# A change to a kernel

A Trainium2 kernel in raw Bass. Each change is traced through the code before it is run; then its result is given, and at the end why.

## The kernel

This version passes the check below. Parts that the changes do not touch are left out, as marked.

~~~python
import concourse.bass as bass
from concourse import mybir
from contextlib import ExitStack
F32 = mybir.dt.float32
F32R = mybir.dt.float32r
F16 = mybir.dt.float16
I32 = mybir.dt.int32
U32 = mybir.dt.uint32
ALU = mybir.AluOpType
ACT = mybir.ActivationFunctionType
AX = mybir.AxisListType
class Tally:
    def __init__(self, sem):
        self.sem, self.n, self.off = sem, 0, 0
    def mark(self, ins):
        ins.then_inc(self.sem, 1)
        self.n += 1
        return self.n + self.off
    def now(self):
        return self.n + self.off
def program(nc, x, src, dst, rel, ln_w, w_rel, w_root, conv_b, wo, rw, rb, w1, b1, w2, b2, sw1, sb1, sw2, sb2, out):
    N, D = x.shape
    E = src.shape[0]
    R, _, F = w_rel.shape
    NE, _, HID = w1.shape
    NS = sw1.shape[0]
    NX = NE + NS
    P = 128
    T = -(-N // P)
    rows = [min(P, N - t * P) for t in range(T)]
    KD = D // P
    KH = HID // P
    NP = 628
# ... lines 34 to 41 left out
    KEYS = R * N
    WK = 126
    WD = WK // R
    NW = -(-KEYS // WK)
# ... lines 46 to 48 left out
    FK = 96
    KF = -(-F // FK)
    frows = [min(FK, F - k * FK) for k in range(KF)]
    DH = D // 2
    TOPK = 2
    NT = (TOPK * N + NE * (P - 1)) // P
# ... lines 55 to 58 left out
    with ctx:
        def sb(name, shape, dt=F32):
            return ctx.enter_context(nc.sbuf_tensor(name, shape, dt))
        def sem(name):
            return ctx.enter_context(nc.semaphore(name))
        xt = sb("xt", [P, 2, KD, NP], F32R)
        y_acc = sb("y_acc", [P, T, D])
        ident = sb("ident", [P, P])
        W_REL, W_ROOT, W_O = R * KD * F, KD * F, KF * D
        UNIT = KD * HID
        assert UNIT == KH * D
        arena_r = sb("arena_r", [P, 2 * (W_ROOT + W_REL + KF * P)], F32R)
        def cut(at, n):
            return arena_r[:, at:at + n]
        rel_at = 2 * W_ROOT
        yt_at = rel_at + 2 * W_REL
        wo_at = yt_at - 2 * W_O
        ht_at = 4 * UNIT
        assert wo_at >= rel_at and ht_at + 4 * KH * NP <= yt_at
        root_hl = [cut(i * W_ROOT, W_ROOT).rearrange("p (k f) -> p k f", k=KD) for i in range(2)]
        rel_hl = [cut(rel_at + i * W_REL, W_REL).rearrange("p (r k f) -> p r k f", r=R, k=KD) for i in range(2)]
        wo_hl = [cut(wo_at + i * W_O, W_O).rearrange("p (k n) -> p k n", k=KF) for i in range(2)]
# ... lines 81 to 90 stand in the diff
        dst_i, rel_i = (big[0:G, 5 * D + i * EG:5 * D + (i + 1) * EG].bitcast(I32) for i in range(2))
        assert 5 * D + 2 * EG <= big.shape[1]
        lnw_row = big[:, 4 * D:5 * D]
        a_t = big[:, 0:T * R * ND].rearrange("p (s r d) -> p s r d", s=T, r=R)
# ... lines 95 to 97 left out
        assert 2 * UNIT == 4 * D
        SLOT = KD * F
        raw = sb("raw", [P, 2 * SLOT])
        slot = [raw[:, i * SLOT:(i + 1) * SLOT] for i in range(2)]
# ... lines 102 to 111 stand in the diff
        h_at = {0: SLOT - 2 * R * HF, 1: SLOT - R * HF, 2: 0, 3: SLOT, 4: SLOT + R * HF}
        assert T == len(h_at) and 3 * R * HF <= SLOT and SLOT - 2 * R * HF >= D
        h_rel = [raw[:, h_at[t]:h_at[t] + R * HF].rearrange("p (r f) -> p r f", r=R) for t in range(T)]
        work = sb("work", [P, 2 * D])
# ... lines 116 to 122 left out
        key_dif = work[0:CE, dif_at:dif_at + CG * WK // 2].bitcast(F16).rearrange("p (c k) -> p c k", c=CG)
        assert dif_at + CG * WK // 2 <= 2 * D
        x3 = [work[:, i * D:(i + 1) * D] for i in range(2)]
        y_out = [work[:, i * D:(i + 1) * D] for i in range(2)]
# ... lines 127 to 136 stand in the diff
        bias_row = sb("bias_row", [P, F])
# ... lines 138 to 145 stand in the diff
        rstd = sb("rstd", [P, T])
        minus_half = sb("minus_half", [P, 1])
        rstd_1 = sb("rstd_1", [P, T])
# ... lines 149 to 164 left out
        gd = sb("gd", [P, T])
        ge = sb("ge", [P, T])
        gs = sb("gs", [P, T])
# ... lines 168 to 174 stand in the diff
        before = sb("before", [P, P], F16)
        iota_p = sb("iota_p", [P, P], F16)
        iota_t = sb("iota_t", [P, NT])
        ones_f = sb("ones_f", [P, NT])
# ... lines 179 to 181 left out
        til_end = sb("til_end", [P, NE])
        til_at = sb("til_at", [P, NE])
        place = sb("place", [P, T, NE])
        place_2 = sb("place_2", [P, 2, T, NE])
        at_f = sb("at_f", [P, 2, T])
# ... lines 187 to 196 stand in the diff
        tok_i = sb("tok_i", [P, NT], I32)
        ps = [ctx.enter_context(nc.psum_tensor(f"ps{i}", [P, 2, 512], F32)) for i in range(4)]
        def ps_rows(n):
# ... lines 200 to 202 left out
        s_lnw = sem("s_lnw")
        s_convb = sem("s_convb")
# ... lines 205 to 210 stand in the diff
        s_lo = sem("s_lo")
        s_v = sem("s_v")
# ... lines 213 to 232 left out
        s_c = sem("s_c")
# ... lines 234 to 248 left out
        s_b1t = sem("s_b1t")
        s_bt = sem("s_bt")
# ... lines 251 to 262 left out
        s_tok = sem("s_tok")
        s_idx = sem("s_idx")
        s_tab = sem("s_tab")
        s_w = sem("s_w")
        s_wt = sem("s_wt")
        s_wts = sem("s_wts")
        f_h = sem("f_h")
        f_g = sem("f_g")
        f_m = sem("f_m")
        f_hi = sem("f_hi")
# ... lines 273 to 279 stand in the diff
        s_cg = [sem(f"s_cg{i}") for i in range(NCG)]
# ... lines 281 to 290 stand in the diff
        f_acc = sem("f_acc")
        s_out = sem("s_out")
        NG = 5
        U_SW1, U_SW2 = NG, NG + NS
        block = ctx.enter_context(nc.Block())
        @block.sync
        def _(sp):
            def load_x(t):
                for at, n in row_parts(rows[t]):
                    sp.dma_start(y_acc[at:at + n, t, :], x[t * P + at:t * P + at + n, :]).then_inc(s_x[t], 16)
            def raw_free(n):
                if not isinstance(n, int) or n >= 2:
                    sp.wait_ge(s_lo, n - 1)
            load_x(0)
            load_x(1)
            sp.dma_start(lnw_row, ln_w.rearrange("(a n) -> a n", a=1).to_broadcast([P, D])).then_inc(s_lnw, 16)
# ... lines 307 to 311 left out
            sp.dma_start(bias_row[:, :], conv_b.rearrange("(a n) -> a n", a=1).to_broadcast([P, F])).then_inc(s_convb, 16)
# ... lines 313 to 315 left out
            sp.dma_start(wo_raw[0], wo[0:2 * FK, :].rearrange("(k p) n -> p k n", p=FK)).then_inc(s_wo[0], 16)
            for at, n in row_parts(frows[2]):
# ... lines 318 to 326 stand in the diff
                    sp.dma_start(xrow[t * P + at:t * P + at + n, :], x3[t % 2][at:at + n, :]).then_inc(s_x3d[t % 2], 16)
            def load_sw1(e):
                sp.dma_start(slot[1 - e][:, 0:UNIT].rearrange("p (k n) -> p k n", k=KD),
                             sw1[e].rearrange("(k p) n -> p k n", p=P)).then_inc(s_raw[1 - e], 16)
            def load_sw2(e):
                if e >= 1:
                    sp.wait_ge(s_lo, U_SW2 + e)
                sp.dma_start(sw2_raw.rearrange("p (k n) -> p k n", k=KH),
                             sw2[e].rearrange("(k p) n -> p k n", p=P)).then_inc(s_sw2, 16)
            keep_x3(0)
            keep_x3(1)
            sp.wait_ge(s_slot1, 1)
            load_sw1(0)
# ... lines 340 to 350 stand in the diff
                new = sp.value_load(tab[0:1, 1, i:i + 1], min_val=0, max_val=1)
                ring = sp.value_load(tab[0:1, 2, i:i + 1], min_val=0, max_val=1)
                if i >= 2:
                    sp.wait_ge(r_u, i - 1)
# ... lines 355 to 368 stand in the diff
                    load_sw2(1)
            for t in range(T):
                sp.wait_ge(f_acc, 4 * t + 4)
# ... lines 372 to 378 stand in the diff
                     (kf2(slot[1], KD), rel_hl[0][:, 1], rel_hl[1][:, 1]),
                     (kf2(slot[0], KD), root_hl[0], root_hl[1]),
                     (wo_raw[0], wo_hl[0][0:FK, 0:2], wo_hl[1][0:FK, 0:2]),
                     (wo_raw[1], wo_hl[0][0:frows[2], 2], wo_hl[1][0:frows[2], 2])]
        def unit_lo(eng, n):
            raw_v, hi_v, lo_v = gnn_units[n]
            eng.wait_ge(s_hi, n + 1)
            eng.tensor_tensor(lo_v, raw_v, hi_v.bitcast(F32), ALU.subtract).then_inc(s_lo, 1)
# ... lines 387 to 397 left out
        def _(pool):
            k = Tally(s_const)
            k.mark(pool.memset(ident[:, :], 0.0))
            k.mark(pool.iota(iota, [[1, NW * WK]], base=0, channel_multiplier=0,
                             allow_small_or_imprecise_dtypes=True))
            k.mark(pool.iota(first_key[:, :], [[0, 1]], base=0, channel_multiplier=WK,
                             allow_small_or_imprecise_dtypes=True))
            k.mark(pool.iota(last_key[:, :], [[0, 1]], base=WK - 1, channel_multiplier=WK,
                             allow_small_or_imprecise_dtypes=True))
            k.mark(pool.iota(down, [[-1, G]], base=G, channel_multiplier=0,
                             allow_small_or_imprecise_dtypes=True))
            k.mark(pool.iota(up, [[1, G]], base=1, channel_multiplier=0,
                             allow_small_or_imprecise_dtypes=True))
            k.mark(pool.iota(e_idx[:, :], [[1, NE]], base=0, channel_multiplier=0,
                             allow_small_or_imprecise_dtypes=True))
# ... lines 413 to 419 left out
            k.mark(pool.iota(iota_p[:, :], [[1, P]], base=0, channel_multiplier=0,
                             allow_small_or_imprecise_dtypes=True))
            k.mark(pool.iota(iota_t[:, :], [[1, NT]], base=0, channel_multiplier=0,
# ... lines 423 to 428 stand in the diff
            pool.wait_ge(s_const, 1)
            k.mark(pool.affine_select(out=ident[:, :], in_=ident[:, :], compare_op=ALU.not_equal, fill=1.0,
                                      base=0, pattern=[[-1, P]], channel_multiplier=1))
            assert k.n == N_CONST
            own = Tally(s_p)
            pool.wait_ge(s_const, N_CONST)
            def row_scale(t, n):
# ... lines 436 to 444 left out
                pool.tensor_scalar(nmr[0:r, t:t + 1], mv[0:r, t, 0:1], rstd[0:r, t:t + 1], -1.0,
                                   ALU.mult, ALU.mult).then_inc(s_ln, 1)
            row_scale(0, 0)
            for t in range(T):
# ... lines 449 to 452 left out
                own.mark(pool.tensor_scalar(rms[0:r, t:t + 1], sumsq[0:r, t:t + 1], 1.0 / D, 1e-6,
                                            ALU.mult, ALU.add))
                pool.wait_ge(s_p, own.n)
# ... lines 456 to 465 stand in the diff
                                   ALU.mult, ALU.add).then_inc(s_xh, 1)
            for t in range(T):
# ... lines 468 to 470 left out
            pool.wait_ge(s_idx, 1)
# ... lines 472 to 477 left out
            pool.wait_ge(r_u, NT)
            for i in range(2):
                pool.wait_ge(s_yd[i], 16 * len(range(i, NT, 2)))
# ... lines 481 to 497 left out
        def agg_views(t):
            bank = ps[2 + t % 2][0:rows[t]]
            cut = 512 - (F + 1)
# ... lines 501 to 506 left out
        @block.scalar
        def _(act):
# ... lines 509 to 516 stand in the diff
                               ps_rows(n)[:, :, 0:rows[t]], ACT.Copy).then_inc(s_xhi, 1)
            def unit_hi(n):
# ... lines 519 to 524 left out
                act.activation(hi_v, raw_v, ACT.Copy).then_inc(s_hi, 1)
            def h_out(t):
                act.wait_ge(s_h, t + 1)
                act.wait_ge(s_lo, 3)
                act.activation(h_rel[t][0:rows[t], :, 0:F], ps[h_bank(t)][0:rows[t], :, 0:F], ACT.Copy).then_inc(s_hs, 1)
            for s in range(T + 1):
                if s < T:
# ... lines 532 to 536 left out
                    v.mark(act.activation(h0[t % 2][0:r, :], y_acc[0:r, t, :], ACT.Identity,
                                          bias=nmr[0:r, t:t + 1], scale=rstd[0:r, t:t + 1]))
# ... lines 539 to 547 left out
                if s == T - 1:
                    act.wait_ge(s_win, 1)
# ... lines 550 to 556 stand in the diff
                with act.Fori(0, number) as j:
                    group = group_of(first, j)
                    for h in range(2):
                        act.wait_ge(s_eq[h], before + j + 1)
                        for c in (2 * h, 2 * h + 1):
                            ins = act.activation(key_dif[:, c, :], iota[0:CE, w * WK:(w + 1) * WK], ACT.Identity,
                                                 bias=key_t[:, c, bass.ds(group, 1)], scale=-1.0)
                        ins.then_inc(s_dif[h], 1)
            def window_out(w):
                u = w % 2
                act.wait_ge(s_c, w + 1)
# ... lines 568 to 570 left out
                act.activation(a_t[:, T - 1, :, w * WD:(w + 1) * WD],
                               ps[u][:, 1, 0:WK].rearrange("p (d r) -> p r d", r=R), ACT.Copy).then_inc(s_at, 1)
                for t in tiles_done(w):
                    h_out(t)
            for w in range(NW):
# ... lines 576 to 585 left out
                if w == NW - 2:
                    act.wait_ge(s_small, 32)
                    act.activation(rw_hl[:, :, 0, :], rw_sb[:, :, :], ACT.Copy).then_inc(s_rw, 1)
            window_out(NW - 1)
            def split_hi(e, second):
                raw_v, hi_v, _ = unit_views(e, second)
                if second:
                    act.wait_ge(s_sw2, 16 * (e + 1))
                else:
                    act.wait_ge(s_raw[1 - e], 16 * (2 + (e == 1)))
                act.activation(hi_v, raw_v, ACT.Copy).then_inc(s_hi, 1)
            def rows_out(t):
# ... lines 598 to 602 left out
                act.activation(x3[t % 2][0:r, :], y_acc[0:r, t, :], ACT.Identity,
                               bias=nmr[0:r, t:t + 1], scale=rstd[0:r, t:t + 1]).then_inc(s_x3, 1)
# ... lines 605 to 631 left out
            act.activation(g_t.rearrange("p (a n) -> p a n", a=2), ps[0][0:2 * NE, :, 0:NL],
                           ACT.Copy).then_inc(s_gts, 1)
            act.wait_ge(s_gd, 1)
            act.activation(ge[:, :], gd[:, :], ACT.Exp).then_inc(s_ge, 1)
            def hidden(q):
                act.wait_ge(f_h, q + 1)
                if q < 2:
                    act.wait_ge(s_x3d[q], 16 * sum(len(row_parts(rows[t])) for t in range(q, T, 2)))
# ... lines 640 to 648 stand in the diff
            def rows_t_out(i):
                act.wait_ge(r_t, i + 1)
                act.activation(xg_t, ps[2][:, :, :].rearrange("p a n -> p (a n)"), ACT.Copy).then_inc(r_x, 1)
# ... lines 652 to 679 stand in the diff
            def step(ins):
                v.mark(ins)
                dve.wait_ge(s_v, v.n)
            dve.wait_ge(s_const, N_CONST)
            def stats(t, n, ready, value):
# ... lines 685 to 688 left out
                dve.wait_ge(s_v, v.n)
                dve.bn_aggr(mv[0:r, t, :], st[0:r, :, :]).then_inc(s_mv, 1)
                dve.wait_ge(s_mv, n + 1)
            def split_rows_lo(t, n):
                dve.wait_ge(s_xhi, n + 1)
                cols = slice(t * P, t * P + rows[t])
                dve.tensor_tensor(xt[:, 1, :, cols], ps_rows(n)[:, :, 0:rows[t]],
                                  xt[:, 0, :, cols].bitcast(F32), ALU.subtract).then_inc(s_xlo, 1)
# ... lines 697 to 717 left out
            dve.tensor_copy(kmm_b[:, :, :], kmm[:, :].rearrange("p (a b) -> p a b", b=1)
                            .to_broadcast([G, 2, NW])).then_inc(s_kf, 1)
            stats(1, 1, s_x[1], 16)
            for s in range(1, T + 2):
# ... lines 722 to 726 left out
                if 0 <= t < T:
# ... lines 728 to 731 left out
                    dve.scalar_tensor_tensor(xn[t % 2][0:r, :], h0[t % 2][0:r, :], rms[0:r, t:t + 1],
                                             lnw_row[0:r, :], ALU.mult, ALU.mult).then_inc(s_n, 1)
# ... lines 734 to 764 left out
            def split_lo(e, second):
                raw_v, hi_v, lo_v = unit_views(e, second)
                dve.wait_ge(s_hi, (U_SW2 if second else U_SW1) + e + 1)
                dve.tensor_tensor(lo_v, raw_v, hi_v.bitcast(F32), ALU.subtract).then_inc(s_lo, 1)
            dve.wait_ge(s_convb, 16)
            for s in range(T + 2):
                t = s - 1
                if 0 <= t < T:
                    dve.wait_ge(s_yhi, t + 1)
                    for k in range(KF):
                        f, r = frows[k], rows[t]
                        ins = dve.tensor_tensor(yt_hl[1][0:f, k, 0:r], ps[2 + t % 2][0:f, 1, k * P:k * P + r],
# ... lines 777 to 805 left out
                if 0 <= t < T:
# ... lines 807 to 809 left out
                    dve.tensor_tensor(y_acc[0:r, t, :], y_acc[0:r, t, :],
                                      ps[0][0:r, :, :].rearrange("p a n -> p (a n)"), ALU.add).then_inc(s_x2, 1)
# ... lines 812 to 815 left out
            for n in range(2):
# ... lines 817 to 821 left out
                dve.wait_ge(s_v, v.n)
            for t in range(T):
                v.mark(dve.max(top[:, t, :], gate[:, t, :]))
            dve.wait_ge(s_v, v.n)
            for t in range(T):
                v.mark(dve.max_index(top_i[:, t, :], top[:, t, :], gate[:, t, :]))
            dve.wait_ge(s_v, v.n)
# ... lines 829 to 833 left out
            dve.tensor_tensor(mask[:, :, :], one_hot[:, 0], one_hot[:, 1], ALU.add).then_inc(s_mask, 1)
            dve.tensor_tensor(gd[:, :], top[:, :, 1], top[:, :, 0], ALU.subtract).then_inc(s_gd, 1)
# ... lines 836 to 857 left out
            for j in range(2):
                ins = dve.tensor_tensor(hot_hi[:, j * T:(j + 1) * T, :], hot_hi[:, j * T:(j + 1) * T, :],
                                        token[:, :].rearrange("p (t a) -> p t a", a=1).to_broadcast([P, T, NT]),
# ... lines 861 to 880 stand in the diff
            def hidden_lo(q):
                dve.wait_ge(f_hi, q + 1)
                dve.tensor_tensor(ht_hl[1][:, q, :], g_sb[q % 2], ht_hl[0][:, q, :].bitcast(F32),
                                  ALU.subtract).then_inc(f_lo, 1)
            for q in range(2):
# ... lines 886 to 891 stand in the diff
            step(dve.tensor_tensor(pr[:, 1, :], pr[:, 0, :], ge[:, :], ALU.mult))
# ... lines 893 to 910 stand in the diff
                    dve.wait_ge(s_yd[i % 2], 16 * (i // 2))
# ... lines 912 to 926 stand in the diff
                dve.wait_ge(s_cg[k % NCG], 16 * (k // NCG + 1))
                dve.wait_ge(f_acc, 2 * k)
                dve.scalar_tensor_tensor(y_acc[0:r, t, :], cg[k % NCG][0:r, :], pr[0:r, j, t:t + 1], y_acc[0:r, t, :],
                                         ALU.mult, ALU.add).then_inc(f_acc, 1)
            def add_block(b):
# ... lines 932 to 934 left out
                dve.tensor_tensor(y_acc[0:rows[t], t, h * DH:(h + 1) * DH], y_acc[0:rows[t], t, h * DH:(h + 1) * DH],
                                  ps[2 + b % 4 // 2][0:rows[t], b % 2, :], ALU.add).then_inc(f_acc, 1)
# ... lines 937 to 940 left out
        def _(pe):
            def hilo(out_ap, parts, start=True, stop=True):
                n = 3 * len(parts)
                k = 0
                for (lh, ll), (rh, rl) in parts:
                    for a, b in ((lh, rh), (lh, rl), (ll, rh)):
                        ins = pe.matmul(out_ap, a, b, start=start and k == 0, stop=stop and k == n - 1)
                        k += 1
                return ins
            for used in (*s_used, *s_eq):
                pe.sem_inc(used, 1)
            pe.wait_ge(s_const, N_CONST)
            pe.wait_ge(s_kf, 1)
            for n, v in enumerate((key_f, src_f)):
                for j in range(CG):
                    c = (CG * n + j) * G
                    pe.transpose(ps[2][0:CE, 0, c:c + G], v[:, j * CE:(j + 1) * CE], ident[0:G, 0:G])
            for n in range(2):
                ins = pe.matmul(ps[3][0:NW, 0, n * G:(n + 1) * G], kmm_b[:, n, :], ident[0:G, 0:G],
# ... lines 960 to 966 stand in the diff
                    pe.wait_ge(s_xlo, n - 1 if n < T else n)
                for k in range(KD):
# ... lines 969 to 982 left out
            for t in range(2, T):
# ... lines 984 to 986 left out
                if t >= 3:
                    pe.wait_ge(s_xlo, t - 2)
                    if t == 3:
                        pe.wait_ge(s_win, 1)
                        pe.wait_ge(s_lo, R)
                    else:
                        pe.wait_ge(s_b1t, 1)
# ... lines 994 to 1009 left out
            def window_counts(w, window):
# ... lines 1011 to 1026 left out
                at = 0
                for part in range(H_PARTS):
# ... lines 1029 to 1033 left out
                    at = end
# ... lines 1035 to 1079 left out
            def up_half(e, m, a):
                return hilo(hidden_bank(KH * e + m)[:, a, 0:NL],
                            [((sw1_hl[e][0][:, k, m * P:(m + 1) * P], sw1_hl[e][1][:, k, m * P:(m + 1) * P]),
                              (xt[:, 0, k, a * NL:(a + 1) * NL], xt[:, 1, k, a * NL:(a + 1) * NL]))
                             for k in range(KD)])
            pe.wait_ge(s_lo, 3)
            pe.wait_ge(s_at, NW)
# ... lines 1087 to 1117 left out
            pe.wait_ge(s_lo, U_SW1 + 1)
# ... lines 1119 to 1129 left out
            up_half(0, 0, 1).then_inc(f_h, 1)
            pe.wait_ge(s_gts, 1)
            for t in range(T):
                ins = pe.transpose(ps[1][0:rows[t], 0, 2 * t * NE:2 * (t + 1) * NE],
# ... lines 1134 to 1142 stand in the diff
                last = min(t, T - 1)
                for s in range(last + 1):
# ... lines 1145 to 1158 stand in the diff
                if i >= 1:
                    pe.wait_ge(r_x, i)
                for k in range(KD):
                    ins = pe.transpose(ps_rows(None)[:, k, :], xg[i % 2][:, k * P:(k + 1) * P], ident[:, :])
                ins.then_inc(r_t, 1)
# ... lines 1164 to 1215 stand in the diff
            pe.wait_ge(f_lo, 2 * KH)
            pe.wait_ge(f_g, 4)
            for b in range(2 * T):
# ... lines 1219 to 1222 left out
                    pe.wait_ge(f_acc, 2 * (b - 4) + 2)
                hilo(o, [((ht_hl[0][:, KH * e + m, cols], ht_hl[1][:, KH * e + m, cols]),
                          (sw2_hl[e][0][:, m, h * DH:(h + 1) * DH], sw2_hl[e][1][:, m, h * DH:(h + 1) * DH]))
# ... lines 1226 to 1233 stand in the diff
       "L0_gnn_wo_weight", "L0_ffn_rW", "L0_ffn_rb", "L0_ffn_W1", "L0_ffn_b1", "L0_ffn_W2", "L0_ffn_b2",
       "L0_ffn_sW1", "L0_ffn_sb1", "L0_ffn_sW2", "L0_ffn_sb2"]
# ... lines 1236 to 1248 left out
~~~

## The check

Each version is built for the chip and then run in the instruction-level simulator with its race detector on. The run must end, and the outputs must be finite and agree with the reference within bounds. A version can fail by a data race, a semaphore race, a deadlock, NaN or inf, wrong values, a read of memory that it has not written, or a refusal by the build. The simulator fills memory that was never written with NaN and refuses most reads of bytes that still belong to an earlier tile.

## Change 1, to the kernel above

~~~diff
--- before.py
+++ after.py
@@ -81,10 +81,20 @@
         yt_hl = [cut(yt_at + i * KF * P, KF * P).rearrange("p (k n) -> p k n", k=KF) for i in range(2)]
         sw1_hl = [[cut((2 * e + i) * UNIT, UNIT).rearrange("p (k n) -> p k n", k=KD) for i in range(2)]
                   for e in range(NS)]
-        sw2_hl = [[xt[:, i].rearrange("p k n -> p (k n)")[:, e * UNIT:(e + 1) * UNIT]
+        xt_flat = xt[:, :, :, :].rearrange("p a k n -> p (a k n)")
+        sw2_hl = [[xt_flat[:, (2 * e + i) * UNIT:(2 * e + i + 1) * UNIT]
                    .rearrange("p (k n) -> p k n", k=KH) for i in range(2)] for e in range(NS)]
+        B_GAP = 32
+        KB = 2 * B_GAP + NX
+        b2_hl = xt_flat[0:KB, 2 * NS * UNIT:2 * NS * UNIT + D]
+        w_t = xt_flat[0:KB, 2 * NS * UNIT + D:2 * NS * UNIT + D + NP]
         ht_hl = [cut(ht_at + i * 2 * KH * NP, 2 * KH * NP).rearrange("p (q n) -> p q n", q=2 * KH) for i in range(2)]
-        assert 2 * UNIT <= KD * NP
+        assert 2 * NS * UNIT + D + NP <= 2 * KD * NP
+        hh_at = ht_at + 4 * KH * NP
+        assert hh_at + 4 * HID <= yt_at + 2 * KF * P
+        hh = [[cut(hh_at + (2 * b + i) * HID, HID).rearrange("p (m n) -> p m n", m=KH) for i in range(2)]
+              for b in range(2)]
+        w2_hl = [[cut((2 * b + i) * UNIT, UNIT).rearrange("p (k n) -> p k n", k=KH) for i in range(2)] for b in range(2)]
         big = sb("big", [P, max(T * R * ND, 6 * D)])
         h0 = [big[:, i * D:(i + 1) * D] for i in range(2)]
         xn = [big[:, (2 + i) * D:(3 + i) * D] for i in range(2)]
@@ -102,10 +112,11 @@
         tile = sb("tile", [P, KF * D])
         wo_raw = [tile[0:FK, 0:2 * D].rearrange("p (k n) -> p k n", k=2), tile[0:frows[2], 2 * D:3 * D]]
         xg_t = tile[:, 0:D]
-        h_in = [tile[:, D + i * HID:D + (i + 1) * HID] for i in range(2)]
-        h_t = [tile[:, D + (2 + i) * HID:D + (3 + i) * HID] for i in range(2)]
-        b1_bc = [tile[:, D + (4 + i) * HID:D + (5 + i) * HID] for i in range(2)]
+        h_act = [tile[:, D + i * HID:D + (i + 1) * HID].rearrange("p (m n) -> p m n", m=KH) for i in range(2)]
         sw2_raw = sb("sw2_raw", [P, UNIT])[:, :]
+        h_in_at = D + 2 * HID + T * (P + NT)
+        h_in = [tile[:, h_in_at + i * HID:h_in_at + (i + 1) * HID] for i in range(2)]
+        assert h_in_at + 2 * HID <= KF * D
         xrow = nc.dram_tensor("xrow", [N, D], F32).ap()
         yrow = nc.dram_tensor("yrow", [NT * P, D], F32).ap()
         HF = F + 2
@@ -127,10 +138,9 @@
         g_sb = [work[:, i * NP:(i + 1) * NP] for i in range(2)]
         late = sb("late", [P, D])
         iota = late[:, 0:NW * WK // 2].bitcast(F16)
-        b2_sb = late[0:NX, :]
+        b2_raw = late[0:KB, :]
         mid = sb("mid", [P, 3 * F])
         z_sb, m_sb, e_sb = (mid[:, i * F:(i + 1) * F] for i in range(3))
-        w_t = mid[0:NX, 0:NP]
         g_t = mid[0:2 * NE, 0:NP]
         key_t = mid[0:CE, 0:CG * G].rearrange("p (j g) -> p j g", j=CG)
         src_t = mid[0:CE, CG * G:2 * CG * G].rearrange("p (j g) -> p j g", j=CG)
@@ -138,8 +148,10 @@
         rw_sb = sb("rw_sb", [P, KD, NE])
         rw_hl = sb("rw_hl", [P, KD, 2, NE], F32R)
         rb_row = sb("rb_row", [P, NE])
-        b1_rows = sb("b1_rows", [NX * KH, P])
-        b1_t = sb("b1_t", [P, NX * KH])
+        b1_rows = sb("b1_rows", [NS * KH, P])
+        b1_t = sb("b1_t", [P, NS * KH])
+        b1_sb = sb("b1_sb", [NE, HID])
+        b1_tile = sb("b1_tile", [P, KH, NT])
         zeros = sb("zeros", [1, 512], F16)
         st = sb("st", [P, 2, 6])
         mv = sb("mv", [P, T, 2])
@@ -168,7 +180,8 @@
         pr = sb("pr", [P, 2, T])
         hot = sb("hot", [P, 2, T, NE])
         e_idx = sb("e_idx", [P, NE])
-        w_sb = sb("w_sb", [P, T, NX])
+        w_sb = sb("w_sb", [P, T, KB])
+        w_hi = sb("w_hi", [P, T, NX], F32R)
         one_hot = sb("one_hot", [P, 2, T, NE])
         mask = sb("mask", [P, T, NE], F16)
         ones_h = sb("ones_h", [P, P], F16)
@@ -187,10 +200,13 @@
         at_i = sb("at_i", [P, 2, T], I32)
         at_hi = sb("at_hi", [P, 2, T], I32)
         at_lo = sb("at_lo", [P, 2, T], I32)
-        hot_lo = sb("hot_lo", [P, 2 * T, P], F16)
-        hot_hi = sb("hot_hi", [P, 2 * T, NT], F16)
-        is_past = sb("is_past", [1, NT, NE])
-        til_e = sb("til_e", [1, NT])
+        hot_lo = tile[:, D + 2 * HID:D + 2 * HID + T * P].bitcast(F16).rearrange("p (c n) -> p c n", c=2 * T)
+        hot_hi = tile[:, D + 2 * HID + T * P:D + 2 * HID + T * (P + NT)].bitcast(F16).rearrange("p (c n) -> p c n", c=2 * T)
+        is_past = sb("is_past", [NE, NT, NE])
+        til_e = sb("til_e", [NE, NT])
+        til_hot = sb("til_hot", [NE, NT])
+        e_row = sb("e_row", [NE, 1])
+        til_kept = sb("til_kept", [1, NT])
         til_new = sb("til_new", [1, NT])
         til_run = sb("til_run", [1, NT])
         tab = sb("tab", [1, 3, NT], I32)
@@ -205,6 +221,12 @@
         s_small = sem("s_small")
         s_b1 = sem("s_b1")
         s_b2 = sem("s_b2")
+        s_z = sem("s_zero")
+        s_b2hi = sem("s_btwohi")
+        s_b2lo = sem("s_btwolo")
+        s_eh = sem("s_tilehot")
+        s_bg = sem("s_bgather")
+        s_sp = [sem(f"s_spec{i}") for i in range(2)]
         s_raw = [sem(f"s_raw{i}") for i in range(2)]
         s_const = sem("s_const")
         s_hi = sem("s_hi")
@@ -273,7 +295,6 @@
         f_lo = sem("f_lo")
         s_w1 = [sem(f"s_wone{i}") for i in range(2)]
         s_w2 = [sem(f"s_wtwo{i}") for i in range(2)]
-        s_bb = [sem(f"s_bb{i}") for i in range(2)]
         s_sw2 = sem("s_stwo")
         s_xg = [sem(f"s_xg{i}") for i in range(2)]
         s_yd = [sem(f"s_yrow{i}") for i in range(2)]
@@ -281,10 +302,13 @@
         r_t = sem("r_t")
         r_x = sem("r_x")
         r_u = sem("r_u")
-        r_b = sem("r_b")
+        r_c = sem("r_c")
+        r_h = sem("r_h")
         r_g = sem("r_g")
-        r_h = sem("r_h")
-        r_ht = sem("r_ht")
+        r_hi = sem("r_hi")
+        r_lo = sem("r_lo")
+        r_w2hi = sem("r_wtwohi")
+        r_w2lo = sem("r_wtwolo")
         r_d = sem("r_d")
         r_y = sem("r_y")
         f_y = sem("f_y")
@@ -318,9 +342,10 @@
                 sp.dma_start(wo_raw[1][at:at + n], wo[2 * FK + at:2 * FK + at + n, :]).then_inc(s_wo[1], 16)
             sp.dma_start(rw_sb[:, :, :], rw.rearrange("(k p) e -> p k e", p=P)).then_inc(s_small, 16)
             sp.dma_start(rb_row[:, :], rb.rearrange("(a n) -> a n", a=1).to_broadcast([P, NE])).then_inc(s_small, 16)
-            sp.wait_ge(s_c, NW)
-            sp.dma_start(b2_sb[0:NE, :], b2).then_inc(s_b2, 16)
-            sp.dma_start(b2_sb[NE:NX, :], sb2).then_inc(s_b2, 16)
+            sp.wait_ge(s_z, 1)
+            for part in range(3):
+                sp.dma_start(b2_raw[part * B_GAP:part * B_GAP + NE, :], b2).then_inc(s_b2, 16)
+                sp.dma_start(b2_raw[part * B_GAP + NE:part * B_GAP + NX, :], sb2).then_inc(s_b2, 16)
             def keep_x3(t):
                 sp.wait_ge(s_x3, t + 1)
                 for at, n in row_parts(rows[t]):
@@ -340,11 +365,23 @@
             keep_x3(2)
             sp.wait_ge(s_agg, T)
             load_sw1(1)
-            for t in range(3, T):
-                keep_x3(t)
-            load_sw2(0)
             w1v = w1.rearrange("e (k p) n -> e p k n", p=P)
             w2v = w2.rearrange("e (k p) n -> e p k n", p=P)
+            def load_first_w1(e):
+                sp.dma_start(big[:, e * UNIT:(e + 1) * UNIT].rearrange("p (k n) -> p k n", k=KD), w1v[e]) \
+                    .then_inc(s_sp[e], 16)
+            def load_first_w2(e):
+                sp.wait_ge(s_lo, U_SW1 + NS - e)
+                sp.dma_start(slot[e][:, 0:UNIT].rearrange("p (k n) -> p k n", k=KH), w2v[e]).then_inc(s_sp[e], 16)
+            load_first_w1(0)
+            keep_x3(3)
+            load_first_w1(1)
+            load_first_w2(1)
+            keep_x3(4)
+            load_sw2(0)
+            load_first_w2(0)
+            for e in range(2):
+                sp.wait_ge(s_sp[e], 32)
             sp.wait_ge(s_tab, 1)
             for i in range(NT):
                 e = sp.value_load(tab[0:1, 0, i:i + 1], min_val=0, max_val=NE - 1)
@@ -355,14 +392,7 @@
                 sp.dma_start(big[:, bass.ds(ring * UNIT, UNIT)].rearrange("p (k n) -> p k n", k=KD),
                              w1v[bass.ds(e, 1)].rearrange("e p k n -> (e p) k n"), cond=new).then_inc(s_w1[i % 2], 16)
                 if i >= 2:
-                    sp.wait_ge(r_b, i - 1)
-                else:
-                    sp.wait_ge(s_lo, NG)
-                sp.dma_start(b1_bc[i % 2], b1[bass.ds(e, 1), :].to_broadcast([P, HID])).then_inc(s_bb[i % 2], 16)
-                if i >= 2:
-                    sp.wait_ge(r_d, i - 1)
-                else:
-                    sp.wait_ge(s_lo, U_SW1 + NS)
+                    sp.wait_ge(r_w2lo, i - 1)
                 sp.dma_start(raw[:, bass.ds(ring * SLOT, UNIT)].rearrange("p (k n) -> p k n", k=KH),
                              w2v[bass.ds(e, 1)].rearrange("e p k n -> (e p) k n"), cond=new).then_inc(s_w2[i % 2], 16)
                 if i == 5:
@@ -372,7 +402,7 @@
                 for at, n in row_parts(rows[t]):
                     sp.dma_start(out[t * P + at:t * P + at + n, :], y_acc[at:at + n, t, :]).then_inc(s_out, 16)
             sp.wait_ge(s_out, 16 * sum(len(row_parts(r)) for r in rows))
-        N_CONST = 19
+        N_CONST = 21
         def kf2(v, n):
             return v.rearrange("p (k n) -> p k n", k=n)
         gnn_units = [(kf2(slot[0], KD), rel_hl[0][:, 0], rel_hl[1][:, 0]),
@@ -423,6 +453,9 @@
                              allow_small_or_imprecise_dtypes=True))
             k.mark(pool.iota(token[:, :], [[P, T]], base=0, channel_multiplier=1,
                              allow_small_or_imprecise_dtypes=True))
+            k.mark(pool.iota(e_row[:, :], [[0, 1]], base=0, channel_multiplier=1,
+                             allow_small_or_imprecise_dtypes=True))
+            k.mark(pool.memset(w_sb[:, :, :], 0.0))
             pool.wait_ge(s_const, 14)
             k.mark(pool.affine_select(out=before[:, :], in_=before[:, :], compare_op=ALU.is_ge, fill=0.0,
                                       base=-1, pattern=[[1, P]], channel_multiplier=-1))
@@ -456,10 +489,14 @@
                 pool.tensor_tensor(rms[0:r, t:t + 1], rms[0:r, t:t + 1], minus_half[0:r, :],
                                    ALU.pow).then_inc(s_rms, 1)
             pool.wait_ge(s_lo, 2)
-            for n in range(2, NG):
-                unit_lo(pool, n)
+            unit_lo(pool, 2)
+            pool.wait_ge(s_lo, 3)
             for t in range(T):
                 pool.memset(h_rel[t][:, :, F:HF], 1.0).then_inc(s_ones, 1)
+            for n in range(3, NG):
+                unit_lo(pool, n)
+            pool.wait_ge(s_c, NW)
+            pool.memset(late[:, :], 0.0).then_inc(s_z, 1)
             for t in range(T):
                 r = rows[t]
                 pool.tensor_scalar(y_acc[0:r, t, :], y_acc[0:r, t, :], rstd_1[0:r, t:t + 1], nmr[0:r, t:t + 1],
@@ -509,8 +546,8 @@
             v = Tally(s_a)
             for to, frm in ((dst_i, dst), (rel_i, rel), (src_i, src)):
                 act.dma_start(to, frm.rearrange("(p e) -> p e", e=EG)).then_inc(s_edge, 16)
-            act.dma_start(b1_rows[0:NE * KH, :], b1.rearrange("e (m p) -> (e m) p", p=P)).then_inc(s_b1, 16)
-            act.dma_start(b1_rows[NE * KH:NX * KH, :], sb1.rearrange("e (m p) -> (e m) p", p=P)).then_inc(s_b1, 16)
+            act.dma_start(b1_rows[:, :], sb1.rearrange("e (m p) -> (e m) p", p=P)).then_inc(s_b1, 16)
+            act.dma_start(b1_sb[:, :], b1).then_inc(s_b1, 16)
             def split_rows(t, n):
                 act.wait_ge(s_xr, n + 1)
                 act.activation(xt[:, 0, :, t * P:t * P + rows[t]],
@@ -550,7 +587,7 @@
                     window_next = next_regs(act, -1)
                 if s == 2:
                     act.wait_ge(s_bt, 1)
-                    act.activation(b1_t[:, :], ps[2][:, 1, 0:NX * KH], ACT.Copy).then_inc(s_b1t, 1)
+                    act.activation(b1_t[:, :], ps[2][:, 1, 0:NS * KH], ACT.Copy).then_inc(s_b1t, 1)
             act.wait_ge(s_n, T)
             def window_difs(w, window):
                 first, number, before = window
@@ -640,9 +677,8 @@
                     act.wait_ge(s_xr, 2 * T)
                 else:
                     act.wait_ge(f_lo, q - 1)
-                col = NE * KH + q
                 act.activation(g_sb[q % 2].rearrange("p (a n) -> p a n", a=2), hidden_bank(q)[:, :, 0:NL],
-                               ACT.Gelu, bias=b1_t[:, col:col + 1]).then_inc(f_g, 1)
+                               ACT.Gelu, bias=b1_t[:, q:q + 1]).then_inc(f_g, 1)
             def hidden_hi(q):
                 act.wait_ge(f_m, q + 1)
                 act.activation(ht_hl[0][:, q, :], g_sb[q % 2], ACT.Copy).then_inc(f_hi, 1)
@@ -652,28 +688,58 @@
             def store_y(i):
                 act.wait_ge(r_y, i + 1)
                 act.dma_start(yrow[i * P:(i + 1) * P, :], y_out[i % 2]).then_inc(s_yd[i % 2], 16)
+            def tile_gelu(i):
+                act.wait_ge(r_h, i + 1)
+                if i == 0:
+                    act.wait_ge(s_bg, 1)
+                elif i >= 2:
+                    act.wait_ge(r_lo, i - 1)
+                for m in range(KH):
+                    ins = act.activation(h_act[i % 2][:, m, :], ps[3][:, i % 2, m * P:(m + 1) * P], ACT.Gelu,
+                                         bias=b1_tile[:, m, i:i + 1])
+                ins.then_inc(r_g, 1)
+                if i >= 2:
+                    act.wait_ge(r_d, i - 1)
+                act.wait_ge(r_g, i + 1)
+                act.activation(hh[i % 2][0], h_act[i % 2], ACT.Copy).then_inc(r_hi, 1)
+            def ring_of(i):
+                return act.value_load(tab[0:1, 2, i:i + 1], min_val=0, max_val=1)
+            def w2_hi(i, ring):
+                act.wait_ge(s_w2[i % 2], 16 * (i // 2 + 1))
+                if i >= 2:
+                    act.wait_ge(r_d, i - 1)
+                act.activation(w2_hl[i % 2][0], raw[:, bass.ds(ring * SLOT, UNIT)].rearrange("p (k n) -> p k n", k=KH),
+                               ACT.Copy).then_inc(r_w2hi, 1)
             hidden(0)
             hidden(1)
             hidden_hi(0)
             hidden_hi(1)
             hidden(2)
+            act.wait_ge(s_tab, 1)
+            rings = [ring_of(0), ring_of(1)]
+            w2_hi(0, rings[0])
             hidden(3)
             act.wait_ge(s_lo, NG)
             rows_t_out(0)
             hidden_hi(2)
             hidden_hi(3)
+            w2_hi(1, rings[1])
+            rows_t_out(1)
+            tile_gelu(0)
             for i in range(NT):
-                act.wait_ge(r_b, i + 1)
-                act.activation(h_in[i % 2], h_in[i % 2], ACT.Gelu).then_inc(r_g, 1)
+                ring_next = ring_of(i + 2) if i + 2 < NT else None
+                if i + 2 < NT:
+                    rows_t_out(i + 2)
                 if i + 1 < NT:
-                    rows_t_out(i + 1)
-                act.wait_ge(r_h, i + 1)
-                act.activation(h_t[i % 2], ps[1][:, 1, 0:HID], ACT.Copy).then_inc(r_ht, 1)
-                if i >= 1:
-                    store_y(i - 1)
-                if i in (1, 8):
-                    split_hi(i // 8, True)
-            store_y(NT - 1)
+                    tile_gelu(i + 1)
+                if i + 2 < NT:
+                    w2_hi(i + 2, ring_next)
+                store_y(i)
+                if i in (3, 9):
+                    split_hi(i // 9, True)
+                if i == 5:
+                    act.wait_ge(s_b2, 96)
+                    act.activation(b2_hl, b2_raw, ACT.Copy).then_inc(s_b2hi, 1)
         @block.vector
         def _(dve):
             v = Tally(s_v)
@@ -861,20 +927,28 @@
                                         ALU.mult)
                 ins.then_inc(s_hl, 1)
             step(dve.tensor_tensor(is_past[:, :, :],
-                                   til_end[0:1, :].rearrange("p (a e) -> p a e", a=1).to_broadcast([1, NT, NE]),
-                                   iota_t[0:1, :].rearrange("p (i a) -> p i a", a=1).to_broadcast([1, NT, NE]),
+                                   til_end[0:NE, :].rearrange("p (a e) -> p a e", a=1).to_broadcast([NE, NT, NE]),
+                                   iota_t[0:NE, :].rearrange("p (i a) -> p i a", a=1).to_broadcast([NE, NT, NE]),
                                    ALU.is_le))
             step(dve.tensor_reduce(til_e[:, :], is_past[:, :, :], AX.X, ALU.add))
             step(dve.tensor_scalar(til_e[:, :], til_e[:, :], float(NE - 1), None, ALU.min))
-            v.mark(dve.tensor_copy(tab[:, 0, :], til_e[:, :]))
+            dve.tensor_scalar(til_hot[:, :], til_e[:, :], e_row[:, :], None, ALU.is_equal).then_inc(s_eh, 1)
+            v.mark(dve.tensor_copy(tab[:, 0, :], til_e[0:1, :]))
             v.mark(dve.memset(til_new[:, 0:1], 1.0))
-            step(dve.tensor_tensor(til_new[:, 1:NT], til_e[:, 1:NT], til_e[:, 0:NT - 1], ALU.not_equal))
-            v.mark(dve.tensor_copy(tab[:, 1, :], til_new[:, :]))
-            step(dve.tensor_tensor_scan(til_run[:, :], ones_f[0:1, :], til_new[:, :], 1.0, ALU.mult, ALU.add))
+            step(dve.tensor_tensor(til_new[:, 1:NT], til_e[0:1, 1:NT], til_e[0:1, 0:NT - 1], ALU.not_equal))
+            step(dve.tensor_tensor_scan(til_run[:, :], ones_f[0:1, :], til_new[:, :], -1.0, ALU.mult, ALU.add))
             step(dve.tensor_copy(tab[:, 2, :], til_run[:, :]))
-            dve.tensor_scalar(tab[:, 2, :], tab[:, 2, :], 1, None, ALU.bitwise_and).then_inc(s_tab, 1)
+            step(dve.tensor_scalar(tab[:, 2, :], tab[:, 2, :], 1, None, ALU.bitwise_and))
+            step(dve.tensor_tensor(til_kept[:, :], til_run[:, :], til_e[0:1, :], ALU.not_equal))
+            step(dve.scalar_tensor_tensor(til_kept[:, :], til_run[:, :], 1.0, til_kept[:, :], ALU.is_gt, ALU.max))
+            dve.tensor_tensor(tab[:, 1, :], til_new[:, :], til_kept[:, :], ALU.mult).then_inc(s_tab, 1)
             dve.wait_ge(s_tok, 1)
             dve.tensor_copy(tok_i[:, :], ps[1][:, 1, 64:64 + NT]).then_inc(s_idx, 1)
+            dve.wait_ge(s_bt, 2)
+            dve.tensor_copy(b1_tile[:, :, :], ps[1][:, 1, 96:96 + KH * NT].rearrange("p (m n) -> p m n", m=KH)) \
+                .then_inc(s_bg, 1)
+            def ring_of(i):
+                return dve.value_load(tab[0:1, 2, i:i + 1], min_val=0, max_val=1)
             def hidden_scale(q):
                 dve.wait_ge(f_g, q + 1)
                 dve.tensor_scalar(g_sb[q % 2], g_sb[q % 2], 1.0 / NS, None, ALU.mult).then_inc(f_m, 1)
@@ -886,6 +960,7 @@
                 hidden_scale(q)
             for q in range(2):
                 hidden_lo(q)
+            rings = [ring_of(0), ring_of(1)]
             dve.wait_ge(s_ge, 1)
             step(dve.tensor_scalar(gs[:, :], ge[:, :], 1.0, None, ALU.add))
             step(dve.reciprocal(pr[:, 0, :], gs[:, :]))
@@ -893,18 +968,24 @@
             for j in range(2):
                 pj = pr[:, j, :].rearrange("p (t a) -> p t a", a=1).to_broadcast([P, T, NE])
                 v.mark(dve.tensor_tensor(hot[:, j], one_hot[:, j], pj, ALU.mult))
-            step(dve.memset(w_sb[:, :, NE:NX], 1.0 / NS))
-            dve.tensor_tensor(w_sb[:, :, 0:NE], hot[:, 0], hot[:, 1], ALU.add).then_inc(s_w, 1)
+            for at in (0, 2 * B_GAP):
+                v.mark(dve.memset(w_sb[:, :, at + NE:at + NX], 1.0 / NS))
+                v.mark(dve.tensor_tensor(w_sb[:, :, at:at + NE], hot[:, 0], hot[:, 1], ALU.add))
+            dve.wait_ge(s_v, v.n)
+            step(dve.tensor_copy(w_hi[:, :, :], w_sb[:, :, 0:NX]))
+            dve.tensor_tensor(w_sb[:, :, B_GAP:B_GAP + NX], w_sb[:, :, 0:NX], w_hi[:, :, :].bitcast(F32),
+                              ALU.subtract).then_inc(s_w, 1)
             for q in range(2, 4):
                 hidden_scale(q)
             for q in range(2, 4):
                 hidden_lo(q)
-            def add_b1(i):
-                dve.wait_ge(r_u, i + 1)
-                dve.wait_ge(s_bb[i % 2], 16 * (i // 2 + 1))
-                if i >= 2:
-                    dve.wait_ge(r_h, i - 1)
-                dve.tensor_tensor(h_in[i % 2], ps[1][:, 0, 0:HID], b1_bc[i % 2], ALU.add).then_inc(r_b, 1)
+            def tile_lo(i):
+                dve.wait_ge(r_hi, i + 1)
+                dve.tensor_tensor(hh[i % 2][1], h_act[i % 2], hh[i % 2][0].bitcast(F32), ALU.subtract).then_inc(r_lo, 1)
+            def w2_lo(i, ring):
+                dve.wait_ge(r_w2hi, i + 1)
+                dve.tensor_tensor(w2_hl[i % 2][1], raw[:, bass.ds(ring * SLOT, UNIT)].rearrange("p (k n) -> p k n", k=KH),
+                                  w2_hl[i % 2][0].bitcast(F32), ALU.subtract).then_inc(r_w2lo, 1)
             def keep_y(i):
                 dve.wait_ge(r_d, i + 1)
                 if i >= 2:
@@ -912,15 +993,31 @@
                 else:
                     dve.wait_ge(f_lo, 4)
                 dve.tensor_copy(y_out[i % 2], ps[0][:, :, :].rearrange("p a n -> p (a n)")).then_inc(r_y, 1)
-            add_b1(0)
+            def keep_u(i):
+                dve.wait_ge(r_u, i + 1)
+                if i >= 2:
+                    dve.wait_ge(r_h, i - 1)
+                dve.tensor_copy(h_in[i % 2], ps[1][:, i % 2, 0:HID]).then_inc(r_c, 1)
+            w2_lo(0, rings[0])
+            keep_u(0)
+            w2_lo(1, rings[1])
+            tile_lo(0)
             for i in range(NT):
+                ring_next = ring_of(i + 2) if i + 2 < NT else None
                 if i + 1 < NT:
-                    add_b1(i + 1)
+                    keep_u(i + 1)
+                    tile_lo(i + 1)
                 keep_y(i)
-                if i in (2, 9):
-                    split_lo(i // 8, True)
+                if i + 2 < NT:
+                    w2_lo(i + 2, ring_next)
+                if i in (3, 9):
+                    split_lo(i // 9, True)
+                if i == 5:
+                    dve.wait_ge(s_b2hi, 1)
+                    dve.tensor_tensor(b2_hl[2 * B_GAP:KB], b2_raw[2 * B_GAP:KB, :], b2_hl[2 * B_GAP:KB].bitcast(F32),
+                                      ALU.subtract).then_inc(s_b2lo, 1)
             dve.wait_ge(s_wt, 1)
-            dve.tensor_copy(w_t[:, 0:N], ps[1][0:NX, :, :].rearrange("p a n -> p (a n)")[:, 0:N]).then_inc(s_wts, 1)
+            dve.tensor_copy(w_t[:, 0:N], ps[1][0:KB, :, :].rearrange("p a n -> p (a n)")[:, 0:N]).then_inc(s_wts, 1)
             def add_routed(k):
                 t, j = k // 2, k % 2
                 r = rows[t]
@@ -960,7 +1057,7 @@
                                 start=True, stop=True)
             ins.then_inc(s_kt, 1)
             pe.wait_ge(s_b1, 32)
-            pe.transpose(ps[2][:, 1, 0:NX * KH], b1_rows[:, :], ident[0:NX * KH, 0:NX * KH]).then_inc(s_bt, 1)
+            pe.transpose(ps[2][:, 1, 0:NS * KH], b1_rows[:, :], ident[0:NS * KH, 0:NS * KH]).then_inc(s_bt, 1)
             def rows_t(source, ready, t, n):
                 pe.wait_ge(ready, t + 1)
                 if n >= 2:
@@ -1134,9 +1231,6 @@
                                    g_t[:, t * P:t * P + rows[t]], ident[0:2 * NE, 0:2 * NE])
             ins.then_inc(s_g, 1)
             up_half(0, 1, 1).then_inc(f_h, 1)
-            pe.wait_ge(s_lo, U_SW1 + 2)
-            up_half(1, 0, 0)
-            up_half(1, 0, 1).then_inc(f_h, 1)
             pe.wait_ge(s_mask, 1)
             for t in range(T + 1):
                 o = ps[1][:, 1, t * NE:(t + 1) * NE]
@@ -1145,14 +1239,22 @@
                     ins = pe.matmul(o, (before if s == t else ones_h)[0:rows[s], :], mask[0:rows[s], s, :],
                                     start=s == 0, stop=s == last)
             ins.then_inc(s_pos, 1)
-            pe.wait_ge(f_g, 1)
-            up_half(1, 1, 0)
+            pe.wait_ge(s_lo, U_SW1 + 2)
+            up_half(1, 0, 0)
+            up_half(1, 0, 1).then_inc(f_h, 1)
             pe.wait_ge(s_hl, 2)
             for c in range(2 * T):
                 r = rows[c % T]
                 ins = pe.matmul(ps[1][:, 1, 64:64 + NT], hot_lo[0:r, c, :], hot_hi[0:r, c, :],
                                 start=c == 0, stop=c == 2 * T - 1)
             ins.then_inc(s_tok, 1)
+            pe.wait_ge(f_g, 1)
+            up_half(1, 1, 0)
+            pe.wait_ge(s_eh, 1)
+            for m in range(KH):
+                ins = pe.matmul(ps[1][:, 1, 96 + m * NT:96 + (m + 1) * NT], b1_sb[:, m * P:(m + 1) * P], til_hot[:, :],
+                                start=True, stop=True)
+            ins.then_inc(s_bt, 1)
             up_half(1, 1, 1).then_inc(f_h, 1)
             def tile_rows(i):
                 pe.wait_ge(s_xg[i % 2], 16 * (i // 2 + 1))
@@ -1164,52 +1266,54 @@
             def tile_up(i, ring):
                 pe.wait_ge(r_x, i + 1)
                 pe.wait_ge(s_w1[i % 2], 16 * (i // 2 + 1))
-                if i >= 1:
-                    pe.wait_ge(r_b, i)
+                if i >= 2:
+                    pe.wait_ge(r_c, i - 1)
                 for k in range(KD):
-                    ins = pe.matmul(ps[1][:, 0, 0:HID], xg_t[:, k * P:(k + 1) * P],
+                    ins = pe.matmul(ps[1][:, i % 2, 0:HID], xg_t[:, k * P:(k + 1) * P],
                                     big[:, bass.ds(ring * UNIT + k * HID, HID)], start=k == 0, stop=k == KD - 1)
                 ins.then_inc(r_u, 1)
             def tile_hidden(i):
-                pe.wait_ge(r_g, i + 1)
-                if i >= 1:
-                    pe.wait_ge(r_ht, i)
+                pe.wait_ge(r_c, i + 1)
+                if i >= 2:
+                    pe.wait_ge(r_g, i - 1)
                 for m in range(KH):
-                    ins = pe.transpose(ps[1][:, 1, m * P:(m + 1) * P], h_in[i % 2][:, m * P:(m + 1) * P], ident[:, :])
+                    ins = pe.transpose(ps[3][:, i % 2, m * P:(m + 1) * P], h_in[i % 2][:, m * P:(m + 1) * P], ident[:, :])
                 ins.then_inc(r_h, 1)
-            def tile_down(i, ring):
-                pe.wait_ge(r_ht, i + 1)
-                pe.wait_ge(s_w2[i % 2], 16 * (i // 2 + 1))
+            def tile_down(i):
+                pe.wait_ge(r_lo, i + 1)
+                pe.wait_ge(r_w2lo, i + 1)
                 if i >= 1:
                     pe.wait_ge(r_y, i)
                 for h in range(2):
-                    for m in range(KH):
-                        ins = pe.matmul(ps[0][:, h, :], h_t[i % 2][:, m * P:(m + 1) * P],
-                                        raw[:, bass.ds(ring * SLOT + m * D + h * DH, DH)],
-                                        start=m == 0, stop=m == KH - 1)
+                    ins = hilo(ps[0][:, h, :], [((hh[i % 2][0][:, m, :], hh[i % 2][1][:, m, :]),
+                                                 (w2_hl[i % 2][0][:, m, h * DH:(h + 1) * DH],
+                                                  w2_hl[i % 2][1][:, m, h * DH:(h + 1) * DH])) for m in range(KH)])
                 ins.then_inc(r_d, 1)
             def ring_of(i):
                 return pe.value_load(tab[0:1, 2, i:i + 1], min_val=0, max_val=1)
             pe.wait_ge(s_tab, 1)
-            ring = ring_of(0)
+            ring_next = ring_of(0)
             pe.wait_ge(f_g, 2)
             tile_rows(0)
             pe.wait_ge(s_idx, 1)
-            tile_up(0, ring)
+            pe.wait_ge(s_bg, 1)
+            tile_up(0, ring_next)
+            ring_next = ring_of(1)
             tile_rows(1)
+            pe.wait_ge(f_g, 4)
+            tile_hidden(0)
             for i in range(NT):
-                ring, ring_next = (ring_next if i else ring), (ring_of(i + 1) if i + 1 < NT else None)
-                tile_hidden(i)
+                ring, ring_next = ring_next, ring_of(i + 2) if i + 2 < NT else None
                 if i + 1 < NT:
-                    tile_up(i + 1, ring_next)
+                    tile_up(i + 1, ring)
                 if i + 2 < NT:
                     tile_rows(i + 2)
-                if i == 0:
-                    pe.wait_ge(f_g, 3)
-                tile_down(i, ring)
+                if i + 1 < NT:
+                    tile_hidden(i + 1)
+                tile_down(i)
             pe.wait_ge(s_w, 1)
             for t in range(T):
-                ins = pe.transpose(ps[1][:, :, :].rearrange("p a n -> p (a n)")[0:NX, t * P:t * P + rows[t]],
+                ins = pe.transpose(ps[1][:, :, :].rearrange("p a n -> p (a n)")[0:KB, t * P:t * P + rows[t]],
                                    w_sb[0:rows[t], t, :], ident[0:rows[t], 0:rows[t]])
             ins.then_inc(s_wt, 1)
             pe.wait_ge(s_lo, U_SW2 + NS)
@@ -1226,8 +1330,8 @@
                          for e in range(NS) for m in range(KH)], stop=False)
                 if b == 0:
                     pe.wait_ge(s_wts, 1)
-                    pe.wait_ge(s_b2, 32)
-                pe.matmul(o, w_t[:, t * P:t * P + rows[t]], b2_sb[:, h * DH:(h + 1) * DH],
+                    pe.wait_ge(s_b2lo, 1)
+                pe.matmul(o, w_t[:, t * P:t * P + rows[t]], b2_hl[:, h * DH:(h + 1) * DH],
                           start=False, stop=True).then_inc(f_y, 1)
     return nc
 INS = ["x", "src", "dst", "edge_type_2", "L0_gnn_ln_weight", "L0_gnn_W_rel", "L0_gnn_W_root", "L0_gnn_conv_bias",
~~~

### Trace

**Step 1. The hunks in order.**
- Views: `sw2_hl`, `b2_hl` and `w_t` move into `xt_flat`; `hh` and `w2_hl` go into `arena_r`; `h_act`, `hot_lo`, `hot_hi` and `h_in` go into `tile`; `b2_raw` is `late[0:KB]`.
- Small buffers: `b1_rows` and `b1_t` shrink. `b1_sb`, `b1_tile`, `w_hi`, `til_hot`, `e_row` and `til_kept` are new, and `w_sb` is KB wide.
- Semaphores: `s_z`, `s_b2hi`, `s_b2lo`, `s_eh`, `s_bg`, `s_sp`, `r_c`, `r_hi`, `r_lo`, `r_w2hi` and `r_w2lo` are added; `s_bb`, `r_b` and `r_ht` go.
- sync: six b2 DMAs after `s_z`, four early weight loads, and the b1 load removed.
- gpsimd: two more constants, earlier `h_rel` ones, and a memset of `late`.
- scalar: Gelu on transposed tiles, and hi copies of tile, w2 and b2.
- vector: `til_hot`, `tab[:, 1]` with kept experts, `b1_tile`, `keep_u`, and lo parts.
- tensor: reordered `up_half` calls, b1 matmuls in `ps[1][:, 1, 96:...]`, `tile_up` in `ps[1]` bank i%2, `tile_hidden` in `ps[3]` bank i%2, hi/lo `tile_down`, and a KB-row bias matmul.

**Step 2. Sizes.** The uses give D=1024, KD=8, T=5, DH=512, UNIT=2048, HID=256, KH=2, R=2 and NS=2. `xt_flat` has 2·8·628=10048 columns; the views need 8192+1024+628=9844. `hh` spans 13216..14240. The arena ends at 48F+768, which is 14592 if F=288; the value of F is not printed. In `tile`, with NT about 17, `h_in_at`=1536+5·145=2261 and the end is 2773, under 3072. SBUF growth is about cancelled by moving `hot_lo` and `hot_hi`.

**Step 3. Are the reused bytes free?** `w2_hl[0]` is `sw1_hl[0]`. Act writes it after `hidden(2)`, so f_h≥3 and both `up_half(0, ...)` groups are finished. `w2_hl[1]` is written after `hidden(3)`, f_h≥4. `sw2_hl` and `b2_hl` are written at i=3, 5 and 9, after the last reads of `xt`. Slot 1 is preloaded after s_lo≥6 and slot 0 after s_lo≥7, matching the `split_lo` calls that read sw1 there. `big` is preloaded after `sp.wait_ge(s_agg, T)`. The line incrementing `s_agg` is left out, though it already guards slot 0, where `h_rel[0..2]` lie.

**Step 4. `late` and the ones.** Unit 2 is the last unit reading `raw`, and `pool.wait_ge(s_lo, 3)` precedes the `h_rel` memsets. The memset of `late` follows s_c≥NW, and the b2 DMAs follow `s_z`. Six DMAs give 96, the value act waits for. The printed later consumers of pool work come after the windows, so no cycle shows.

**Step 5. Kept experts.** The scan starts at -1, so runs count 0, 1, 2. At a run's first tile a load is skipped only when run==expert and run≤1, which is what the preloads hold: expert 0 in ring 0 and expert 1 in ring 1. If expert 0 has no tile, run 0 has e=1 and a load is issued. SP waits for both `s_sp[e]` at 32 before any `s_w1` or `s_w2` DMA. For i≥2, r_u≥i-1 and r_w2lo≥i-1 cover tiles up to i-2, and a ring's former run ends no later than i-2.

**Step 6. Can the tile loop deadlock?** Start: `w2_hi(0)` needs SP's i=0 load, which has no tile wait. `rows_t_out(0)`, `tile_up(0)`, `keep_u(0)`, `tile_hidden(0)`, `tile_gelu(0)` and `tile_lo(0)` follow in turn. Middle, i=4: `tile_up(5)` needs r_x 6 (given in act's trip 3) and r_c 4. `tile_hidden(5)` needs r_c 6 and r_g 4. `tile_gelu(5)` needs r_d 4. `tile_down(4)` needs r_lo 5 and r_w2lo 5. `keep_y(4)` needs r_d 5. `w2_hi(6)` needs SP's load 6, gated by r_w2lo 5. All are already given or come earlier in the chain. `load_sw2(1)` at SP i=5 needs s_lo 8, given by DVE in trip 3. The last trip drops i+1 and i+2. No cycle.

**Step 7. PSUM in the tile loop.** `keep_u(i)` reads `ps[1]` bank i%2 while `tile_up(i+1)` writes the other; tile i+2 waits r_c i+1. `ps[3]` alternates likewise under r_g, and `tile_hidden(0)` follows f_g≥4. `tile_down` waits r_y. Closed.

**Step 8. Bias arithmetic.** The b2 rows are hi, hi, lo; the w rows are w, w−w_hi, w, rounded by the F32R copy. This gives hi·hi+lo·hi+hi·lo. The gaps are zero on both sides. The lo subtract starts both its inputs and its output at partition 64. `til_hot` selects the expert of each tile against `b1_sb`.

**Step 9. Bank 1 of `ps[1]` before the loop.** Tokens go to columns 64:64+NT, then `.then_inc(s_tok, 1)`. DVE then runs `dve.wait_ge(s_tok, 1)` and `dve.tensor_copy(tok_i[:, :], ps[1][:, 1, 64:64 + NT]).then_inc(s_idx, 1)`. After the token matmuls PE waits f_g≥1, runs `up_half(1, 1, 0)`, waits `s_eh`, and writes `ps[1][:, 1, 96 + m * NT:...]`. Does any of those waits order the write after the DVE read? `s_eh` is incremented by `til_hot`, many DVE instructions before the `tok_i` copy. `f_g` comes from act's `hidden(0)`, which waits `f_h` and the x3 stores, not `s_idx`. `pe.wait_ge(s_idx, 1)` stands only before `tile_up(0)`, after the b1 matmuls. So nothing orders them.

**Step 10. Does it count?** The columns are disjoint (64..80 against 96..129), but both are the same 2 KiB bank across 128 partitions. The Trainium skill, on PSUM, says a TensorE write and a VectorE read in one bank and quadrant collide even at disjoint columns, and asks for semaphore guarding by bank. Timing may separate them: 24 matmuls of `up_half(1, 1, 0)` stand between, against about a dozen short DVE steps. That is no ordering. The printed tile loop keeps concurrent accesses in separate banks, unlike this place.

**Step 11. Later reads of that bank.** `b1_tile` is read after s_bt≥2, and `tile_up(1)` in bank 1 follows PE's wait on `s_bg`. These close.

**Step 12. Weighing.** Loops, rings, views and arithmetic hold on the printed lines. The one open place is the b1 matmul write to bank 1 of `ps[1]` against the `tok_i` copy, with no wait between them. The forecast is a data race by PSUM bank conflict. The doubt is whether the check looks at order or only at overlap in time and bytes.

Verdict before the run: it fails with a data race (chance of passing: 42 in 100).

### Result

The version failed with a data race.

~~~text
PsumBankConflict: PSUM bank conflict (core 0): PE WRITE(ps1) and the earlier DVE READ(ps1) both use PSUM bank 3, partitions 0-31, and nothing orders them: the earlier instruction is DVE instruction #478 and engine PE is only synchronized with DVE instructions through #468.
Prior Instruction I-3665 : DVE TensorCopy wait:S[s_tok]>=1 out=[dt.int32@tok_i_set:[[17, 128], [1, 17]]] in=[dt.float32@ps1_set+576:[[1024, 128], [1, 17]]]  update:S[s_idx]++1
Current Instruction I-7073 :  PE Matmult wait:S[s_tilehot]>=1 out=[dt.float32@ps1_set+608:[[1024, 128], [1, 17]]] in=[dt.float32@til_hot_set:[[17, 8], [1, 17]], dt.float32@b1_sb_set:[[256, 8], [1, 128]]] start_tensor_calc=True stop_tensor_calc=True tile_size=(32, 128) tile_position=(0, 0) 
~~~

## Trying a fix

Step 9 found it: DVE #478 is its `tok_i` copy at ps1+576, updating `s_idx`; the PE write at ps1+608 is its first b1 matmul after `s_eh` (s_tilehot). PE knows DVE only through #468. A wait on `s_idx` there orders the two.

~~~diff
--- before.py
+++ after.py
@@ -1252,4 +1252,5 @@
             up_half(1, 1, 0)
             pe.wait_ge(s_eh, 1)
+            pe.wait_ge(s_idx, 1)
             for m in range(KH):
                 ins = pe.matmul(ps[1][:, 1, 96 + m * NT:96 + (m + 1) * NT], b1_sb[:, m * P:(m + 1) * P], til_hot[:, :],
~~~

The b1 matmuls now start after the `tok_i` read of their bank. No cycle shows: between `til_hot` and that copy the vector engine waits only for its own steps and `s_tok`, which PE has already incremented. The later `b1_tile` read is covered by `s_bg`. No counts or space change. The remaining risk is a second fault in the long tile loop or the bias arithmetic that this early stop hid, some of it resting on left-out lines. Chance of passing: 77 in 100.

The patched version failed with a data race.

~~~text
RaceCondition: Single-core race (core 0)
READ(hot) without proper synchronization with prior op WRITE(hot) which is DVE instruction #487, but this READ is only synchronized with DVE instructions through #486.
Prior Instruction I-3701 : DVE TensorTensor wait:S[s_v]>=116 out=[dt.float32@hot_set:[[80, 128], [1, 40]]] in=[dt.float32@one_hot_set:[[80, 128], [1, 40]], dt.float32@pr_set:[[10, 128], [1, 5], [0, 8]]] op=AluOpType.mult  update:S[s_v]++1
Current Instruction I-3704 : DVE TensorTensor out=[dt.float32@w_sb_set:[[370, 128], [74, 5], [1, 8]]] in=[dt.float32@hot_set:[[80, 128], [1, 40]], dt.float32@hot_set+40:[[80, 128], [1, 40]]] op=AluOpType.add  update:S[s_v]++1
~~~

### A second try, on top of the first

The first fault is gone: the run reports no PSUM conflict, and another race it had hidden now shows. I-3701, DVE #487, writes `hot`; its [80, 128], [1, 40] output marks one j of the `hot[:, j]` loop. I-3704 adds `hot_set` and `hot_set+40` into `w_sb` and is synchronized only through #486, so #487, the product for j=1, is not known to be complete. Before the change, `step(dve.memset(w_sb[:, :, NE:NX], 1.0 / NS))` waited for `v.n`, which covered both products. The change replaced it with `v.mark(dve.memset(...))`, which only counts, and put its wait after the loop over `at`. Queue order on one engine does not supply that order. A wait for `v.n` ahead of that loop covers both products and serves both of its sums.

~~~diff
--- before.py
+++ after.py
@@ -969,4 +969,5 @@
                 pj = pr[:, j, :].rearrange("p (t a) -> p t a", a=1).to_broadcast([P, T, NE])
                 v.mark(dve.tensor_tensor(hot[:, j], one_hot[:, j], pj, ALU.mult))
+            dve.wait_ge(s_v, v.n)
             for at in (0, 2 * B_GAP):
                 v.mark(dve.memset(w_sb[:, :, at + NE:at + NX], 1.0 / NS))
~~~

At the new wait `v.n` already counts both `hot` products, so their completion alone satisfies it and no cycle can form. Both sums then read finished values; the memsets and sums write disjoint columns, and the existing wait covers them before `w_hi`. The other new vector chains printed pass through `step` or a semaphore. No count or space changes. The risk is a further fault in the tile loop, the hi/lo parts or the bias matmul, none yet shown clean by a run. Chance of passing: 77 in 100.

The patched version passed the check.

The pass confirms that both waits together suffice: the first patched run no longer shows the bank conflict, and the last no longer shows the `hot` race. Both faults are cured. The second try names the wrong product: I-3701, DVE #487, writes `hot_set` without the offset of 40 that `hot[:, 1]` has, so it is the product for j=0; with order reaching only #486, neither product was covered. The b1 matmuls, and `up_half(1, 1, 1)` behind them, now wait for the `tok_i` copy; the first `w_sb` memset waits too, without needing to. The `s_idx` wait before `tile_up(0)` is now redundant. The patched version was not run on a chip.

## Why change 1 failed

The deciding rule for the first fault is in the Trainium skill's PSUM page: a TensorE write and a VectorE read of one bank and quadrant must be ordered, whatever the columns. In the passing kernel no b1 matmul existed. After the token matmuls, the next printed writes that name `ps[1]` came behind `s_idx`, from `tile_up(0)` on.

On a chip an actual overlap raises a collision error and mostly gives the reader wrong data; whether the timing makes them overlap was not run.

The second fault falls under the Trainium skill's VectorE page: program order on that engine alone does not make a read of what an earlier VectorE instruction wrote safe, and a semaphore wait does. The stale reads measured there were between consecutive instructions, and one intervening instruction removed them; here the memset stood between the products and the first sum, so the run shows missing order and not a stale value on a chip.

The trace in hindsight. Steps 9 and 10 found the first reported pair by its true cause.

Step 12 is false: "The one open place". With that place mended alone, the next run stopped at the `hot` read, a second open place that the trace missed when the `step` around the memset became `v.mark`.

The first result settles the doubt in step 12: the checker looks at order within a bank, even with disjoint bytes. Step 2 guessed F, and step 3 left the line incrementing `s_agg` open; the pass of the patched version shows no fault from either.

To carry over. When a new matmul writes into a PSUM bank and quadrant that another engine may still be draining, check that the PE waits for that drain, even when the columns differ. When a `step` becomes a plain `v.mark`, list the earlier writes its wait also covered.
